# A change to a kernel

A Trainium2 kernel in Tile. Each change is traced through the code before it is run; then its result is given, and at the end why.

## The inputs

From the reference program:

~~~python
kernel_name = 'mk_cond_seq_d2_seqx_r2_6e005e'
~~~

The reference program's inputs, by name, type and shape:

~~~text
x: float32 [2, 2048, 512]
cond_1024: float32 [2, 512]
mask_BxSxSx11_ik0: int32 [2, 2048, 2048, 11]
L0_cond_Wq: float32 [512, 512]
L0_cond_bq: float32 [512]
L0_cond_Wk: float32 [512, 512]
L0_cond_bk: float32 [512]
L0_cond_Wv: float32 [512, 512]
L0_cond_bv: float32 [512]
L0_cond_Wo: float32 [512, 512]
L0_cond_bo: float32 [512]
L0_cond_Wln1: float32 [512, 1024]
L0_cond_bln1: float32 [1024]
L0_cond_Wln2: float32 [512, 1024]
L0_cond_bln2: float32 [1024]
L0_cond_W1: float32 [512, 2048]
L0_cond_b1: float32 [2048]
L0_cond_W2: float32 [2048, 512]
L0_cond_b2: float32 [512]
L1_cond_W_self: float32 [512, 1024]
L1_cond_b_self: float32 [512]
L1_cond_w_bias: float32 [11]
L1_cond_b_bias: float32 []
L1_cond_Wq: float32 [2, 512, 512]
L1_cond_bq: float32 [2, 512]
L1_cond_Wk: float32 [2, 512, 512]
L1_cond_bk: float32 [2, 512]
L1_cond_Wout: float32 [2, 16, 32, 512]
L1_cond_bout: float32 [2, 512]
~~~

## The kernel

This version passes the check below. Parts that the changes do not touch are left out, as marked.

~~~python
import math
from collections import deque
from contextlib import ExitStack, contextmanager
import concourse.bass as bass
import concourse.tile as tile
from concourse import mybir
from concourse.bass import ds, ts
from concourse.masks import make_identity
from concourse._compat import with_exitstack
F32 = mybir.dt.float32
F32R = mybir.dt.float32r
F16 = mybir.dt.float16
BF16 = mybir.dt.bfloat16
I32 = mybir.dt.int32
AF = mybir.ActivationFunctionType
ALU = mybir.AluOpType
AX = mybir.AxisListType
PSUM = bass.MemoryType.PSUM
DRAM = bass.MemoryType.DRAM
P = 128
B, S, D = 2, 2048, 512
KC = D // P
H, HD = 16, 32
NG = H // 4
FF = 2048
NFC = FF // P
NT = S // P
# ... lines 28 to 34 stand in the diff
NR = 4 * M
HC = 6
GR = 36
# ... lines 38 to 54 stand in the diff
    p1, f1 = p0 + 1, f0 + 1
    for s, c in ap.ap:
        if s and s % size == 0:
            p1 += (c - 1) * (s // size)
        else:
            f1 += (c - 1) * s
    f0, f1 = f0 * width, f1 * width
    if t.space == PSUM:
# ... lines 63 to 71 stand in the diff
        self.before = last.all if last is not None else ()
class Order:
    LATENCY = {"PE": dict(PE=0, ACT=230, DVE=290, POOL=270, SP=100),
               "ACT": dict(PE=280, ACT=150, DVE=155, POOL=180, SP=100),
# ... lines 76 to 81 left out
        self.data = 0.0
# ... lines 83 to 85 left out
    def add(self, engine, call, name, args, kw):
# ... lines 87 to 100 left out
        c, op.after = cost(engine, name, outs[0], ins, kw)
        op.cost += c
        op.kind = kind(engine, name, args, ins)
        def wait(other, read=False):
            if other is op:
                return
            if other.engine == engine and not other.after:
                late = self.LATENCY[engine][engine] if read else 0
            else:
                late = self.LATENCY[other.engine][engine] + other.after
            deps[other] = max(deps.get(other, 0), other.cost + late)
        for a, write in [(a, False) for a in ins] + [(a, True) for a in outs]:
# ... lines 113 to 117 left out
            for other in met:
                wait(other, not write)
            if write:
                for box, other in use.reads:
                    if meet(box, r):
                        wait(other)
# ... lines 124 to 128 left out
            if not met:
                for other in use.before:
                    wait(other)
# ... lines 132 to 138 left out
        op.engine, op.calls, op.cost, op.deps, op.start = engine, [], 0, {}, None
# ... lines 140 to 143 left out
    def flush(self):
# ... lines 145 to 147 left out
        def ready(op):
            t = max((d.start + late + (d.wait if late else 0) for d, late in op.deps.items()),
# ... lines 150 to 162 left out
        while len(done) < len(self.ops):
# ... lines 164 to 174 left out
            if op.kind is not None and op.kind != self.kind[e]:
                op.start += SWITCH[e]
                self.kind[e] = op.kind
# ... lines 178 to 186 stand in the diff
                if n.left == 0:
                    ready(n)
        done.sort(key=lambda op: (op.start, op.index))
# ... lines 190 to 196 stand in the diff
AHEAD = 100.0
LAUNCH, DONE = 1000.0, 1800.0
BANK = 2048
SWITCH = {"PE": 40.0, "ACT": 1283.0}
def kind(engine, name, args, ins):
    if engine == "PE":
# ... lines 203 to 214 stand in the diff
    if engine == "PE":
        wide = ins[0].dtype == F32
        return n * 0.4167 * (1 if not wide else 2 if name == "transpose" else 4) + 1, 0.0
    if engine == "ACT":
# ... lines 219 to 222 left out
    fast = name in ("tensor_copy", "tensor_scalar", "memset") and not psum
# ... lines 224 to 226 left out
        self.order, self.name, self.engine = order, name, engine
# ... lines 228 to 232 left out
class Slots:
    def __init__(self, order, pool, plan):
        self.order, self.pool, self.plan, self.turn = order, pool, plan, {}
    def __call__(self, tag, shape, dtype, name):
        ring = self.plan.get(tag, [tag])
        i = self.turn[tag] = self.turn.get(tag, -1) + 1
        slot = ring[i % len(ring)]
        t = self.pool.tile(shape, dtype, name=name, tag=slot)
        self.order.home[t.tensor.name] = slot
        return t
# ... lines 243 to 268 stand in the diff
        "kbd": ["l4", "l5", "l6", "l7"], "kv": ["l8"], "kh": ["m1_0", "m1_1"],
        "x2t": ["vf0", "vf1", "ab0", "ab1"], "oos": ["l0", "l1", "l2", "l3"], "sc": ["v0", "v1", "v2"],
        "rwr": ["v3"], "gar": ["h2"], "gmx": ["mv_0", "mv_1"], "gsm": ["tr_0", "tr_1"], "o": el[2:4],
# ... lines 272 to 278 left out
):
    nc = tc.nc
    const = ctx.enter_context(tc.tile_pool(name="const", bufs=1))
    dram = ctx.enter_context(tc.tile_pool(name="dram", bufs=1, space=DRAM))
    sb_pool = ctx.enter_context(tc.tile_pool(name="slots", bufs=1))
# ... lines 284 to 287 left out
    T, V, A, G, Q = (Engine(order, n, e) for n, e in (
        ("PE", nc.tensor), ("DVE", nc.vector), ("ACT", nc.scalar), ("POOL", nc.gpsimd),
        ("SP", nc.sync)))
    sb = Slots(order, sb_pool, places())
    bank = Slots(order, ps_pool, {"st": ["st0", "st1"], "ph": ["mx0", "mx1", "av"],
                                  "pg": ["mx0", "mx1", "av"]})
    def fixed(shape, name, dtype=F32):
        return const.tile(shape, dtype, name=name, tag=name)
    def load(t, src):
        Q.dma_start(out=t, in_=src)
        return t
    def copy(eng, dst, src):
        if eng is A:
            A.copy(dst, src)
        elif eng is G:
            G.tensor_scalar(dst, src, 1.0, 0.0, ALU.mult, ALU.add)
        else:
            V.tensor_copy(dst, src)
    def split(hi, lo, src, eh, el):
        copy(eh, hi, src)
        el.tensor_tensor(lo, src, hi.bitcast(F32), ALU.subtract)
    def mm3(acc, lh, ll, rh, rl, start, stop):
        T.matmul(acc, lhsT=lh, rhs=rh, start=start, stop=False)
        T.matmul(acc, lhsT=lh, rhs=rl, start=False, stop=False)
        T.matmul(acc, lhsT=ll, rhs=rh, start=False, stop=stop)
    kpf = lambda w: w.rearrange("(k p) f -> p k f", p=P)
    eps = fixed([P, 1], "eps")
    G.memset(eps, EPS)
    mods = fixed([P, 2, 2 * KC, B], "mods")
    qb_c = fixed([P, B, KC, 2], "qb_c")
    gsum = fixed([P, B * NT], "gsum")
# ... lines 319 to 333 stand in the diff
        return [load(sb(tag, [P, 2, D], F32, f"x_{b}_{tb}_{i}"),
                     x[b, tb * TB + i * TB // 2:tb * TB + (i + 1) * TB // 2, :]
                     .rearrange("(t p) f -> p t f", p=P)) for i in range(2)]
    order.on = True
    cond_t = load(fixed([P, KC, B], "cond_t"), condT)
    bln = [load(fixed([P, 2 * KC], f"bln{i}"), bc) for i, bc in enumerate((bln1C, bln2C))]
# ... lines 340 to 350 stand in the diff
            T.matmul(pm[:, 0:B], lhsT=w(k), rhs=cond_t[:, k, :], start=(k == 0),
                     stop=(k == KC - 1))
        yield
        V.tensor_scalar(mods[:, i, oc, :], pm[:, 0:B], bln[i][:, oc:oc + 1],
# ... lines 355 to 358 left out
    def up():
        i = n_up[0] = n_up[0] + 1
        i %= 6
        return halves[i // 2][:, i % 2, :] if i < 4 else \
            bank("av" if i == 4 else "misc", [P, TB], F32, f"up_{n_up[0]}")
    def misc():
        n_up[0] += 1
        return bank("misc", [P, TB], F32, f"misc_{n_up[0]}")
# ... lines 367 to 380 stand in the diff
        for i in range(n):
            st = sb("bn", [P, 6], F32, f"st_{name}_{i}")
            V.bn_stats(st, src(i))
            V.bn_aggr(mv[:, i, :], st)
# ... lines 385 to 389 left out
    def norm_block(ps, xt, ln, b, name, hi, lo, tag, stats=None, lows=(V, G)):
# ... lines 391 to 400 left out
        for c in range(KC):
            pt = ps()
            for t in range(4):
                T.transpose(pt[:, ts(t, P)], xt[t // 2][:, t % 2, ts(c, P)], ident)
            hf = sb(tag, [P, TB], F32, f"hf_{name}_{c}")
            A.activation(hf, pt, AF.Identity, bias=mods[:, ln, KC + c, b:b + 1],
# ... lines 407 to 420 stand in the diff
                side.popleft()()
        def product(operands):
            pp = ps()
# ... lines 424 to 431 left out
        def finish_q(g, pp, dst):
            o2 = sb("qk2", [P, 2, TB], F32R, f"q2_{b}_{tb}_{g}")
            A.activation(o2[:, 0, :], pp, AF.Identity, bias=bq_c[:, g:g + 1])
            V.scalar_tensor_tensor(o2[:, 1, :], pp, bq_c[:, g:g + 1],
                                   o2[:, 0, :].bitcast(F32), ALU.add, ALU.subtract)
            Q.dma_start(out=dst, in_=o2.bitcast(F32))
        def finish_k(g, pp, dst):
# ... lines 439 to 500 stand in the diff
            finish_v(t, vf)
            yield
        while side:
# ... lines 504 to 515 stand in the diff
                Q.dma_start(out=kst[i][j][3 * HD:KS, a].bitcast(F32), in_=ones)
    hl_p = [fixed([P, 32], f"hl_{i}", F32R) for i in range(2)]
    for i in range(2):
        G.memset(hl_p[i].bitcast(F32), 0.0)
# ... lines 520 to 525 stand in the diff
            Q.dma_start(out=dst[v * HD:(v + 1) * HD], in_=src[part])
    def load_queries(n, j):
        b, h = heads[n]
        put(qst[n % 2][j].bitcast(F32).rearrange("p a t -> p (a t)"),
# ... lines 530 to 546 stand in the diff
        return (0, *first[m]) if m < NU else (m // NU, m % NU // 2, m % 2)
    def pair_scores(m, c):
# ... lines 549 to 558 stand in the diff
        if n not in m2s:
            m2s[n] = sb("m2", [P, NT, 2], F32, f"m2_{n}")
        sums = sb("sums", [P, TB], BF16, f"sums_{m}")
        V.tensor_tensor_reduce(out=sums, in0=mxs.pop((m, 0)), in1=mxs.pop(m), scale=1.0,
                               scalar=-3.4e38, op0=ALU.add, op1=ALU.max,
                               accum_out=m2s[n][:, t, half:half + 1])
# ... lines 565 to 571 stand in the diff
        tr = sb("tr", [P, 32], F32, f"tr_{n}_{j}")
        V.transpose(tr, hl.bitcast(F32))
        rd = row_dram[n % 2 * 2 + j]
        Q.dma_start(out=rd, in_=tr)
        Q.dma_start(out=qst[n % 2][j].bitcast(F32)[3 * HD:KS].rearrange("v i t -> v (i t)")
                    .rearrange("v (j a c) -> v j a c", a=4, c=32),
                    in_=rd.rearrange("(a v j) c -> v j a c", a=4, v=4)[0:2])
    def scores(u):
        n, qb, kp = u // NU, u % NU // 8, u % 8
# ... lines 581 to 604 stand in the diff
    def weigh(u):
        n, qb, kp = u // NU, u % NU // 8, u % 8
        b, h = heads[n]
        g, hh = h // 4, h % 4
        eh, el = es.pop(u)
        if kp == 0:
            avs[0] = bank("av", [P, 4, VC], F32, f"av_{n}_{qb}")
        av = avs[0]
# ... lines 613 to 631 stand in the diff
        Q.dma_start(
            out=o_dram[b][g][ts(qb, TB), ts(hh, HD)].rearrange("(t p) f -> p t f", p=P), in_=o)
# ... lines 634 to 646 stand in the diff
    class Background:
        def __init__(self, steps, pace):
            self.steps, self.pace, self.due, self.n = steps, pace, 0.0, 0
        def step(self):
# ... lines 651 to 658 left out
    def attend(n, work=None):
        for u in range(n * NU, (n + 1) * NU):
# ... lines 661 to 664 left out
            if m < N:
                magnitude(m)
                pair_scores(m, 0)
                if u < NT // 2:
                    largest(m)
                    first_largest(NT + 2 * u)
                    first_largest(NT + 2 * u + 1)
                elif u == NT // 2:
                    largest_rows(0, 1)
                if m + 1 < N:
# ... lines 675 to 686 stand in the diff
            if work is not None:
                order.gate = gates.get(u - 2)
                work.step()
                order.gate = None
    wo = {}
    def output_weights():
# ... lines 693 to 698 stand in the diff
        ng = len(groups)
        def loaded(t):
            i, r = b * NTB + t // 4, ts(t % 4, P)
            ob = sb("ob" + tail, [P, ng, P], F32, f"ob_{b}_{groups[0]}_{t}")
# ... lines 703 to 741 left out
        for fc in range(KC):
# ... lines 743 to 759 left out
    h2 = {}
    def second_norm(ps, i, xtag, tag):
# ... lines 762 to 765 left out
        hi, lo = h2[i] = [], []
# ... lines 767 to 771 left out
    h1 = {}
    first = [(t, a) for t0 in (0, NT // 2) for a in range(2) for t in range(t0, t0 + NT // 2)]
    def first_largest(m):
        pair_scores(m, 1)
# ... lines 776 to 812 stand in the diff
    largest_rows(0, 0)
    scores(0)
# ... lines 815 to 821 stand in the diff
            yield
            for i in range(4):
                st = sb("bn", [P, 6], F32, f"st_b_{tb}_{i}")
                V.bn_stats(st, xt[i // 2][:, i % 2, :])
# ... lines 826 to 829 left out
        for tb in range(NTB):
# ... lines 831 to 835 left out
    work = Background(second_batch(), PACES[0])
    for n in range(half - 2):
        attend(n, work)
    work.rest()
    for n in range(half - 2, half):
        attend(n)
# ... lines 842 to 848 stand in the diff
    for n in range(half, 2 * half - 4):
        attend(n, work)
    work.rest()
# ... lines 852 to 861 stand in the diff
        n_up[0] += 1
        return bank("ph", [P, TB], F32, f"ph_{n_up[0]}")
    pairs = [bank("st", [P, 2, TB], F32, f"pairs_{i}") for i in range(2)]
    po = [pairs[i // 2][:, i % 2, :] for i in range(4)]
    def weight(shape, name):
        return sb("w", shape, F32R, name)
    w1h, w1l, w2h, w2l = [], [], [], []
# ... lines 869 to 878 stand in the diff
                        (w1h[j][:, k2, :], w1l[j][:, k2, :], kpf(W1)[:, k2, ts(j, 2 * P)]),
                        (w2h[j][:, a:a + 1, :], w2l[j][:, a:a + 1, :],
                         W2[ts(2 * j + a, P), :].rearrange("(o p) f -> p o f", o=1))):
                    r = load(sb("wr", list(h_.shape), F32, f"wr_{n}"), src)
# ... lines 883 to 927 left out
    RC = HC * M
    chunks = [(j, min(HC, H - j)) for j in range(0, H, HC)]
    NCH = len(chunks)
# ... lines 931 to 936 left out
    def folded():
# ... lines 938 to 944 left out
        def spill(dst, shape, src, eh, el):
            n_f[0] += 1
            both = sb("fs", [shape[0], 2, *shape[1:]], F32R, f"fs_{n_f[0]}")
            for v in range(2):
                t = both[:, v]
                if v == 0:
                    hi = t
# ... lines 952 to 981 left out
        for fc in range(KC):
# ... lines 983 to 994 left out
        for d in range(2):
# ... lines 996 to 1010 left out
            for b in range(B):
# ... lines 1012 to 1046 left out
                vf = sb("fv", [RC, D], F32, f"vof_{b}_{d}")
# ... lines 1048 to 1075 left out
    b2_b = load(sb("b2", [P, D], F32, "b2_b"), b2.partition_broadcast(P))
# ... lines 1077 to 1083 left out
    for i in range(B * NTB):
        hi, lo = h2.pop(i)
        nxt = second_norm(misc, i + 1, "x1", "hf_m") if i + 1 < B * NTB else None
        held = None
        gs = {}
        def mlp_out(fc):
            g2 = gs.pop(fc)
# ... lines 1091 to 1094 left out
            rt = load(sb("res", [P, D], F32, f"res_{i}_{t}"), x1_dram[i][ts(t, P), :])
            G.tensor_tensor(rt, rt, b2_b, ALU.add)
            return rt
        for fc in range(NFC):
# ... lines 1099 to 1105 left out
            if fc == NFC - 1 and nxt is not None:
                for _ in nxt:
                    pass
            if fc >= 2:
                mlp_out(fc - 2)
            gf = sb("gf", [P, TB], F32, f"gf_{i}_{fc}")
# ... lines 1112 to 1118 stand in the diff
            if i == 0:
                for _ in range(7):
                    next(out_work, None)
# ... lines 1122 to 1129 left out
        res = [residual(t) for t in range(4)]
# ... lines 1131 to 1136 left out
        for j, work in ((0, out_work), (NTB, lab_work), (B * NTB - 2, fold_work),
                        (B * NTB - 1, graph_work)):
# ... lines 1139 to 1165 left out
    rows = sb("w", [4, B, D], F32, "rows")
    for b in range(B):
        Q.dma_start(out=rows[0:1, b, :], in_=cond_dram[b:b + 1])
# ... lines 1169 to 1176 stand in the diff
        oo = sb("oos", [P, 2, 2, M], F32, f"oo2_{i}")
        Q.dma_start(out=oo.rearrange("p o d m -> p (o d m)"), in_=lab_dram[i])
        ga = gars[:, i % 4]
# ... lines 1180 to 1229 left out
        T.matmul(pp, lhsT=ga, rhs=rwr[:, b, :], start=False, stop=False)
# ... lines 1231 to 1238 left out
        Q.dma_start(out=out[b, ts(t, P), :], in_=o)
# ... lines 1240 to 1292 left out
~~~

## The check

Each version is built for the chip and then run in the instruction-level simulator with its race detector on. The run must end, and the outputs must be finite and agree with the reference within bounds. A version can fail by a data race, a semaphore race, a deadlock, NaN or inf, wrong values, a read of memory that it has not written, or a refusal by the build. The simulator fills memory that was never written with NaN and refuses most reads of bytes that still belong to an earlier tile. Tile gives a tile its slot at its first write; tiles of one tag take their slots in the order in which the code first writes them, while other ready work may be reordered; a deadlock over slots is found when the kernel is built.

## Change 1, to the kernel above

~~~diff
--- before.py
+++ after.py
@@ -28,7 +28,7 @@
 TB = 512
 NTB = S // TB
 NU = NTB * NT // 2
-VC = 1 + 3 * HD
+VC = 1 + 2 * HD
 M = 20
 L = 11
 HM = H * M
@@ -38,17 +38,26 @@
 SCALE = 1.0 / math.sqrt(HD)
 TOP = 14 * math.log(2.0) / SCALE
 EPS = 1e-5
-SHARES = (208, 736), (160, 768), (224, 960)
-PACES = 0.9, 0.33, 0.55
+SHARES = 656, 656, 656
+LOW, WEIGH = 6, 8
+PACES = 1.35, 0.33, 0.55
 NEG = 9000000000000000.0
 class Op:
     __slots__ = ("index", "engine", "calls", "kind", "cost", "after", "deps", "left", "next",
                  "start", "wait")
 def region(ap, home):
     t = ap.tensor
-    span = sum((c - 1) * s for s, c in ap.ap) + 1
     if isinstance(t, bass.DRamTensorHandle) or t.space == DRAM:
-        return t.name, (0, 1, ap.offset, ap.offset + span)
+        box, at = [], ap.offset
+        for k in range(len(t.shape)):
+            step = math.prod(t.shape[k + 1:])
+            i, at = divmod(at, step)
+            ext = sum((c - 1) * (s // step) for s, c in ap.ap
+                      if s and s >= step and (k == 0 or s < step * t.shape[k]))
+            box += [i, i + 1 + ext]
+            if i + ext >= t.shape[k]:
+                return t.name, tuple(v for n in t.shape for v in (0, n))
+        return t.name, tuple(box)
     size = math.prod(t.shape[1:])
     width = mybir.dt.size(ap.dtype)
     p0, f0 = divmod(ap.offset, size)
@@ -63,9 +72,9 @@
         return home[t.name], (0, P, f0 // BANK * BANK, -(-f1 // BANK) * BANK)
     return home.get(t.name, t.name), (p0, p1, f0, f1)
 def meet(a, b):
-    return a[0] < b[1] and b[0] < a[1] and a[2] < b[3] and b[2] < a[3]
+    return all(a[i] < b[i + 1] and b[i] < a[i + 1] for i in range(0, len(a), 2))
 def covers(a, b):
-    return a[0] <= b[0] and b[1] <= a[1] and a[2] <= b[2] and b[3] <= a[3]
+    return all(a[i] <= b[i] and b[i + 1] <= a[i + 1] for i in range(0, len(a), 2))
 class Use:
     def __init__(self, tile, last):
         self.tile, self.writes, self.reads, self.all = tile, [], [], set()
@@ -178,9 +187,10 @@
             self.free[e] = op.start + op.cost
             op.wait = 0
             if op.after:
-                begin = op.start + LAUNCH
+                late = 0.0 if e == "SP" else 690.0
+                begin = op.start + LAUNCH + late
                 op.wait = max(0.0, self.data - begin)
-                self.data = max(self.data, begin) + op.after - DONE
+                self.data = max(self.data, begin) + op.after - DONE - late
             done.append(op)
             for n in op.next:
                 n.left -= 1
@@ -190,7 +200,7 @@
         for op in done:
             for call, args, kw in op.calls:
                 ins = call(*args, **kw)
-                if op.after == 0:
+                if op.after == 0 or op.engine != "SP":
                     self.tc.keep_in_program_order(ins)
             op.calls = op.next = op.deps = None
         self.ops = []
@@ -203,12 +213,15 @@
         return ins[0].dtype in (F16, BF16)
     if engine == "ACT" and name == "activation":
         f = args[2]
-        return None if f in (AF.Identity, AF.Abs) else f
+        return None if f in (AF.Identity, AF.Relu, AF.Square) else f
     return None
 def cost(engine, name, out, ins, kw):
     n = math.prod(c for _, c in out.ap[1:])
     if name == "dma_start":
-        return 470.0, DONE + math.prod(c for _, c in out.ap) * mybir.dt.size(out.dtype) / 180
+        size = mybir.dt.size(out.dtype)
+        rate = 360 if out.ap[-1][1] * size >= 512 else 180
+        after = math.prod(c for _, c in out.ap) * size / rate
+        return (470.0, DONE + after) if engine == "SP" else (1040.0, DONE + 690.0 + after)
     pointers = sum(math.prod(c for _, c in a.ap[1:]) == 1 for a in ins) if n > 1 else 0
     n_in = max([n] + [math.prod(c for _, c in a.ap[1:]) for a in ins])
     psum = any(getattr(a.tensor, "space", None) == PSUM for a in ins)
@@ -243,26 +256,29 @@
 def places():
     w = lambda *ranges: [f"w{i}" for a, b in ranges for i in range(a, b)]
     h = lambda *ranges: [f"h{i}" for a, b in ranges for i in range(a, b)]
-    eh, el = [f"eh{i}" for i in range(5)], [f"el{i}" for i in range(4)]
+    eh, el = [f"eh{i}" for i in range(3)], [f"el{i}" for i in range(4)]
+    d = [f"d{i}" for i in range(4)]
     plan = {
-        "raw": w((0, 4), (17, 23)), "wqk": w((7, 9), (11, 13), (0, 4)), "wv": [f"v{i}" for i in range(4)],
-        "x_a": w((30, 32), (28, 30)), "vs_a": w((23, 24), (4, 5)), "hf_a": ["hf", "ab0"],
-        "kf_a": ["h8", "el3"], "hh0": h((0, 4)), "hl0": h((4, 8)), "hh1": eh[0:4],
-        "hl1": eh[4:5] + el[0:3],
-        "e": w((0, 5)), "va": w((17, 23)), "va_rest": ["l4", "l5"], "eh": eh, "el": el,
-        "ab": ["ab0", "ab1"], "sums": ["l0"], "os": ["l1", "l2"],
-        "vs": w((23, 24)), "bias": w((24, 25)), "qk2": w((25, 27)), "u2": w((27, 28)),
-        "wg": w((28, 30)), "x": w((30, 32)), "kf": ["h8"], "uf": ["h9"], "vf": ["vf0", "vf1"],
+        "raw": d, "raw_v": w((17, 19)), "wv": [f"v{i}" for i in range(4)], "wg_a": w((28, 30)),
+        "wg_b": w((17, 21)), "x_a": w((30, 32), (15, 17)), "vs_a": w((23, 25)),
+        "hf_a": ["hf", "ab0"], "kf_a": ["h8", "el3"], "hh0": h((0, 4)), "hl0": h((4, 8)),
+        "hp1": eh[0:3], "hl1": el[0:2], "ones": ["el2"],
+        "squares": ["l0"], "g_c": ["l1"], "g_b": ["l2"], "w2": ["vf0", "hf"], "bnd": ["h9"],
+        "mag": ["el3"], "part": ["w10"],
+        "e": d, "va": w((17, 21)), "va_rest": ["l2", "l3"], "eh": eh + w((24, 25)), "el": el,
+        "ab": ["ab0", "ab1"], "sums": ["l0"], "os": ["l4", "l5"],
+        "vs": w((23, 24)), "bv": ["vf1"], "bo": w((29, 30)), "qk2": w((25, 27)), "u2": ["h9"],
+        "wg": w((28, 30)), "x": w((30, 32)), "kf": ["h8"], "uf": ["l1"], "vf": ["vf0"],
         "m2": ["m2_0", "m2_1"], "m1": ["m1_0", "m1_1"], "tr": ["tr_0", "tr_1"],
         "rec": ["rec_0", "rec_1"], "mv": ["mv_0", "mv_1"], "rstd": ["rstd_0", "rstd_1"],
         "bn": ["bn_0", "bn_1"],
         "wo": [f"v{i}" for i in range(4)], "xr": ["vf0", "vf1"], "ob": ["h8", "h9"],
         "oo2": w((25, 27)), "x1_a": w((30, 32)), "ob_b": ["l9"], "oo2_b": ["v2"],
-        "w": w((23, 24), (27, 32), (17, 20), (13, 17), (5, 7), (9, 11), (24, 27), (7, 9),
-               (11, 13), (20, 23), (0, 5)),
-        "gh": h((0, 4), (8, 9)), "gl": h((4, 8), (9, 10)), "x1": ["v0", "v1"], "hf_m": ["hf", "v3"],
-        "wr": ["ab0", "ab1"] + el[2:4], "gf": eh[0:2], "g2h": eh[2:4], "g2l": el[0:2], "b2": eh[4:5],
-        "res": el[2:4] + ["ab0", "ab1"],
+        "w": w((23, 24), (28, 29), (30, 32), (17, 19), (13, 17), (5, 7), (9, 11), (25, 27),
+               (29, 30), (7, 9), (11, 13), (19, 21), (24, 25)),
+        "w8": d, "gh": h((0, 4), (8, 9)), "gl": h((4, 8), (9, 10)), "x1": ["v0", "v1"],
+        "hf_m": ["hf", "v3"], "wr": ["ab0", "ab1"] + el[2:4], "gf": el[0:2], "g2": eh[0:2],
+        "b2": eh[2:3], "res": el[2:4] + ["ab0", "ab1"],
         "wbl": ["l0"], "ai": ["l1", "vf0", "vf1"], "af": ["l2"], "cv": ["l3"], "lab1": ["l4", "l5", "l6", "l7"],
         "cvt": ["l8"], "oo": ["l9"],
         "fw": ["vf0", "vf1"], "fv": ["ab0", "ab1"], "fs": ["v2"], "mm": ["l0", "l1", "l2", "l3"],
@@ -319,15 +335,17 @@
     x40 = fixed([P, KC, B, M], "x40")
     qk_dram = [[dram.tile([2, D, S], F32, name=f"qk_{b}_{w}", tag=f"qk_{b}_{w}")
                 for w in range(2)] for b in range(B)]
-    ud_dram = [[dram.tile([2, 2, D, TB], F32, name=f"ud_{b}_{j}", tag=f"ud_{b}_{j}")
-                for j in range(NTB // 2)] for b in range(B)]
-    v_dram = [dram.tile([S, H * VC], BF16, name=f"v_{b}", tag=f"v_{b}") for b in range(B)]
+    ud_dram = [dram.tile([2, D, S // 2], F32, name=f"ud_{b}", tag=f"ud_{b}") for b in range(B)]
+    h_dram = [dram.tile([2, KC, P, TB], F32, name=f"h_{tb}", tag=f"h_{tb}") for tb in range(NTB)]
+    v_dram = [dram.tile([S, H * VC], F16, name=f"v_{b}", tag=f"v_{b}") for b in range(B)]
     o_dram = [[dram.tile([S, P], F32, name=f"o_{b}_{g}", tag=f"o_{b}_{g}")
                for g in range(NG)] for b in range(B)]
     x1_dram = [dram.tile([TB, D], F32, name=f"x1_{i}", tag=f"x1_{i}") for i in range(B * NTB)]
     x2_dram = [dram.tile([TB, D], F32, name=f"x2_{i}", tag=f"x2_{i}") for i in range(B * NTB)]
     lab_dram = [dram.tile([P, 4 * M], F32, name=f"lab_{i}", tag=f"lab_{i}") for i in range(B * NT)]
-    w_dram = [dram.tile([2, P, KC, D], F32, name=f"w_{n}", tag=f"w_{n}") for n in range(2)]
+    w_dram = [[dram.tile([P, 2 * KC * P], F32, name=f"w_{n}_{g}", tag=f"w_{n}_{g}")
+               for g in range(NG)] for n in range(2)]
+    vmul_dram = dram.tile([1, D], F32, name="vmul_row", tag="vmul_row")
     cond_dram = dram.tile([B, D], F32, name="cond_row", tag="cond_row")
     row_dram = [dram.tile([P, 32], F32, name=f"row_{n}", tag=f"row_{n}") for n in range(4)]
     def load_x(b, tb, tag):
@@ -340,11 +358,14 @@
     bq_c = load(fixed([P, KC], "bq_c"), bqC)
     bk_c = load(fixed([P, KC], "bk_c"), bkC)
     x_next = load_x(0, 0, "x_a")
-    raw = lambda src, name: [load(sb("raw", [P, 2, D], F32, f"{name}_{i}"), src[:, 2 * i:2 * i + 2, :])
-                             for i in range(2)]
-    w_ln = [raw(kpf(Wln1)[:, :, ts(hf, D)], f"wln_{hf}") for hf in range(2)]
-    w_raw = [raw(kpf(w), f"wraw_{n}") for n, w in enumerate((Wq, Wk, Wv))]
-    bv_b = load(sb("bias", [P, D], F32, "bv_b"), bv.partition_broadcast(P))
+    def raw(src, name):
+        t = load(sb("raw", [P, KC, D], F32, name), kpf(src))
+        return [t[:, 2 * i:2 * i + 2] for i in range(2)]
+    w_ln = [raw(Wln1[:, ts(hf, D)], f"wln_{hf}") for hf in range(2)]
+    w_raw = [raw(w, f"wraw_{n}") for n, w in enumerate((Wq, Wk))]
+    w_raw.append([load(sb("raw_v", [P, 2, D], F32, f"wraw_v{i}"), kpf(Wv)[:, 2 * i:2 * i + 2])
+                  for i in range(2)])
+    bv_b = load(sb("bv", [P, D], F32, "bv_b"), bv.partition_broadcast(P))
     b1_c = load(fixed([P, NFC], "b1_c"), b1C)
     def modulation(i, oc, w, pm):
         for k in range(KC):
@@ -367,14 +388,57 @@
     for oc in range(2 * KC):
         for _ in modulation(0, oc, lambda k: w_ln[oc // KC][k // 2][:, k % 2, ts(oc % KC, P)], up()):
             pass
-    w_qkv = []
-    for n in range(3):
-        parts = [[sb("wv" if n == 2 else "wqk", [P, 2, D], F32R, f"w{n}_{v}_{i}") for i in range(2)]
-                 for v in range(2)]
-        for k in range(KC):
-            split(parts[0][k // 2][:, k % 2], parts[1][k // 2][:, k % 2], w_raw[n][k // 2][:, k % 2],
-                  A, G)
-        w_qkv.append(parts)
+    squares = sb("squares", [P, 2 * KC * B], F32, "squares")
+    V.tensor_tensor(squares, mods[:, 0].rearrange("p o b -> p (o b)"),
+                    mods[:, 0].rearrange("p o b -> p (o b)"), ALU.mult)
+    g_c = sb("g_c", [P, KC], F32, "g_c")
+    V.tensor_reduce(g_c, squares.rearrange("p (u k b) -> p k u b", u=2, b=B), AX.XY, ALU.add)
+    g_b = sb("g_b", [P, KC, P], BF16, "g_b")
+    V.tensor_copy(g_b, g_c.unsqueeze(2).to_broadcast([P, KC, P]))
+    bound = up()
+    for i in range(2):
+        w2 = sb("w2", [P, 2, D], BF16, f"wv2_{i}")
+        A.activation(w2, w_raw[2][i], AF.Square)
+        for k in range(2):
+            T.matmul(bound, lhsT=g_b[:, 2 * i + k, :], rhs=w2[:, k, :], start=(i + k == 0),
+                     stop=(i + k == 2))
+    bnd = sb("bnd", [P, D], F32, "bnd")
+    A.activation(bnd, bound, AF.Sqrt, scale=1024.0)
+    mag = sb("mag", [P, D], F32, "mag")
+    V.scalar_tensor_tensor(mag, bv_b, -1.0, bv_b, ALU.mult, ALU.max)
+    V.tensor_tensor(bnd, bnd, mag, ALU.add)
+    V.tensor_scalar(bnd, bnd, 2.0 ** -40, None, ALU.max)
+    part = sb("part", [P, 2, D], I32, "part")
+    V.tensor_scalar(part[:, 0], bnd.bitcast(I32), 0x7F800000, None, ALU.bitwise_and)
+    V.tensor_scalar(part[:, 1], bnd.bitcast(I32), 0x7F800000, 0x7F800000, ALU.bitwise_xor,
+                    ALU.bitwise_and)
+    V.tensor_scalar(mag, part[:, 0].bitcast(F32), 2.0 ** -14, None, ALU.mult)
+    Q.dma_start(out=vmul_dram, in_=mag[0:1])
+    vmul = load(fixed([P, KC], "vmul"), vmul_dram.rearrange("o (g p) -> p (o g)", p=P))
+    V.tensor_scalar(bnd, part[:, 1].bitcast(F32), 2.0 ** 13, None, ALU.mult)
+    V.tensor_tensor(bv_b, bv_b, bnd, ALU.mult)
+    for i in range(2):
+        V.tensor_tensor(w_raw[2][i], w_raw[2][i], bnd.unsqueeze(1).to_broadcast([P, 2, D]), ALU.mult)
+    def split_weights(n, g, tag):
+        t = sb(tag, [P, 2, KC, P], F32R, f"w{n}_{g}")
+        for i in range(2):
+            k2 = slice(2 * i, 2 * i + 2)
+            split(t[:, 0, k2], t[:, 1, k2], w_raw[n][i][:, :, ts(g, P)], A, G)
+        return t
+    def store_weights(n, g, t):
+        Q.dma_start(out=w_dram[n][g], in_=t.bitcast(F32).rearrange("p v k c -> p (v k c)"))
+    w_first = [split_weights(n, 0, "wg_a") for n in range(2)]
+    w_v = [[sb("wv", [P, 2, D], F32R, f"wv_{v}_{i}") for i in range(2)] for v in range(2)]
+    for k in range(KC):
+        split(w_v[0][k // 2][:, k % 2], w_v[1][k // 2][:, k % 2], w_raw[2][k // 2][:, k % 2], A, G)
+    def later_weights():
+        for n in range(2):
+            store_weights(n, 0, w_first[n])
+            yield
+        for g in range(1, NG):
+            for n in range(2):
+                store_weights(n, g, split_weights(n, g, "wg_b"))
+                yield
     def statistics(src, n, name, mv=None, rs=None):
         mv = sb("mv", [P, n, 2], F32, f"mv_{name}") if mv is None else mv
         rs = sb("rstd", [P, n], F32, f"rs_{name}") if rs is None else rs
@@ -407,14 +471,29 @@
                          scale=mods[:, ln, c, b:b + 1])
             split(hi(c), lo(c), hf, V, lows[c % 2])
             yield HOLD if c == 0 else None
+    def features(b, tb, p, name):
+        if p:
+            f = [sb("hp1", [P, 2, TB], F32R, f"hp_{b}_{tb}_{i}") for i in range(3)]
+            f = [t[:, i] for t in f for i in range(2)]
+            f += [sb("hl1", [P, TB], F32R, f"hl_{b}_{tb}_{i}") for i in range(2)]
+            return f[0:KC], f[KC:]
+        return [[sb(f"h{v}{p}", [P, TB], F32R, f"h{v}_{b}_{tb}_{c}{name}") for c in range(KC)]
+                for v in "hl"]
     def first_norm(b, tb, ps, xt, fast, to, stats=None):
-        p = tb % 2 if fast else 0
-        to[b, tb] = [[sb(f"h{v}{p}", [P, TB], F32R, f"h{v}_{b}_{tb}_{c}") for c in range(KC)]
-                     for v in "hl"]
+        to[b, tb] = features(b, tb, tb % 2 if fast else 0, "")
         hi, lo = to[b, tb]
         yield from norm_block(ps, xt, 0, b, f"a{b}_{tb}", lambda c: hi[c], lambda c: lo[c],
                               "hf_a" if fast else "hf", stats)
-    def project(b, tb, ps, hi, lo, fast, then=None):
+        if fast:
+            for v in range(2):
+                for c in range(KC):
+                    Q.dma_start(out=h_dram[tb][v, c], in_=to[b, tb][v][c].bitcast(F32))
+    def reload(tb, to, name):
+        to[0, tb] = features(0, tb, 0, name)
+        for c in range(KC):
+            for v in range(2):
+                Q.dma_start(out=to[0, tb][v][c].bitcast(F32), in_=h_dram[tb][v, c])
+    def project(b, tb, ps, hi, lo, fast, groups=range(NG), values=True):
         side = deque()
         def aside():
             if side:
@@ -439,62 +518,51 @@
             kf = sb("kf_a" if fast else "kf", [P, TB], F32, f"kf_{b}_{tb}_{g}")
             A.activation(kf, pp, AF.Identity, bias=bk_c[:, g:g + 1])
             o2 = sb("qk2", [P, 2, TB], F32R, f"k2_{b}_{tb}_{g}")
-            uf = sb("uf", [P, 2, TB // 2], F32, f"uf_{b}_{tb}_{g}")
-            u2 = sb("u2", [P, 2, 2, TB // 2], F32R, f"u2_{b}_{tb}_{g}")
+            uf = sb("uf", [P, TB // 2], F32, f"uf_{b}_{tb}_{g}")
+            u2 = sb("u2", [P, 2, TB // 2], F32R, f"u2_{b}_{tb}_{g}")
             def one():
                 split(o2[:, 0, :], o2[:, 1, :], kf, V, V)
                 Q.dma_start(out=dst, in_=o2.bitcast(F32))
             def two():
-                for v, op in enumerate((ALU.add, ALU.subtract)):
-                    (V if fast else G).tensor_tensor(uf[:, v, :], kf[:, 0:TB // 2],
-                                                     kf[:, TB // 2:TB], op)
+                (V if fast else G).tensor_tensor(uf, kf[:, TB // 2:TB], kf[:, 0:TB // 2],
+                                                 ALU.subtract)
             def three():
                 copy(V, u2[:, 0], uf)
             def four():
-                G.tensor_tensor(u2[:, 1], uf, u2[:, 0].bitcast(F32), ALU.subtract)
-                for v in range(2):
-                    Q.dma_start(
-                        out=ud_dram[b][tb // 2][v][:, ts(g, P), ts(tb % 2, TB // 2)]
-                        .rearrange("c p t -> p c t"), in_=u2[:, v].bitcast(F32))
+                (V if fast else G).tensor_tensor(u2[:, 1], uf, u2[:, 0].bitcast(F32), ALU.subtract)
+                Q.dma_start(out=ud_dram[b][:, ts(g, P), ts(tb, TB // 2)]
+                            .rearrange("v p t -> p v t"), in_=u2.bitcast(F32))
             side.extend((one, two, three, four))
-        for g in range(NG):
+        for g in groups:
             for w in range(2):
                 if fast:
-                    wgh, wgl = ([h[:, k % 2, ts(g, P)] for k in range(KC) for h in [part[k // 2]]]
-                                for part in w_qkv[w])
+                    wg = w_first[w]
                 else:
                     wg = sb("wg", [P, 2, KC, P], F32R, f"wg_{b}_{tb}_{g}_{w}")
-                    for v in range(2):
-                        Q.dma_start(out=wg[:, v].bitcast(F32), in_=w_dram[w][v][:, :, ts(g, P)])
-                    wgh, wgl = ([wg[:, v, k, :] for k in range(KC)] for v in range(2))
+                    Q.dma_start(out=wg.bitcast(F32).rearrange("p v k c -> p (v k c)"),
+                                in_=w_dram[w][g])
+                wgh, wgl = ([wg[:, v, k, :] for k in range(KC)] for v in range(2))
                 for pp in product(lambda k: (wgh[k], wgl[k], hi[k], lo[k])):
                     yield
                 dst = qk_dram[b][w][:, ts(g, P), ts(tb, TB)].rearrange("v p t -> p v t")
                 (finish_k if w else finish_q)(g, pp, dst)
                 yield
-        if then is not None:
-            while side:
-                aside()
-            then()
         def finish_v(t, vf):
-            vs = sb("vs_a" if fast else "vs", [P, H, VC], BF16, f"vs_{b}_{tb}_{t}")
+            vs = sb("vs_a" if fast else "vs", [P, H, VC], F16, f"vs_{b}_{tb}_{t}")
             v3 = vf.rearrange("p (h d) -> p h d", d=HD)
-            def part(n):
-                to = vs[:, :, 1 + n * HD:1 + (n + 1) * HD]
-                copy(A if n < 2 or not fast else V, to, v3)
-                if n == 0:
-                    G.memset(vs[:, :, 0:1], 1.0)
-                if n < 2:
-                    (V if fast and n else G).tensor_tensor(v3, v3, to, ALU.subtract)
-                else:
-                    Q.dma_start(out=v_dram[b][tb * TB + t * P:tb * TB + (t + 1) * P, :],
-                                in_=vs.rearrange("p h c -> p (h c)"))
-            for n in range(3):
-                side.append(lambda n=n: part(n))
-        for t in range(4):
+            def high():
+                copy(A, vs[:, :, 1:1 + HD], v3)
+                G.memset(vs[:, :, 0:1], 1.0)
+            def low():
+                (V if fast else G).tensor_tensor(vs[:, :, 1 + HD:VC], v3, vs[:, :, 1:1 + HD],
+                                                 ALU.subtract)
+                Q.dma_start(out=v_dram[b][tb * TB + t * P:tb * TB + (t + 1) * P, :],
+                            in_=vs.rearrange("p h c -> p (h c)"))
+            side.extend((high, low))
+        for t in range(4 if values else 0):
             for pp in product(lambda k: (hi[k][:, ts(t, P)], lo[k][:, ts(t, P)],
-                                         w_qkv[2][0][k // 2][:, k % 2, :],
-                                         w_qkv[2][1][k // 2][:, k % 2, :])):
+                                         w_v[0][k // 2][:, k % 2, :],
+                                         w_v[1][k // 2][:, k % 2, :])):
                 yield
             vf = sb("vf", [P, D], F32, f"vf_{b}_{tb}_{t}")
             V.tensor_tensor(vf, pp, bv_b, ALU.add)
@@ -504,12 +572,15 @@
             aside()
             yield
     KS = 3 * HD + 2
-    kst, qst, ust = [None, None], [None, None], [None, None]
+    VT = 7
+    kst, qst, ust = [None] * 3, [None, None], [None, None]
     def stacks(i):
-        for s, n, name in ((kst, KS, "kst"), (qst, KS, "qst"), (ust, 3 * HD, "ust")):
-            s[i] = [sb(f"w{dict(kst=5, qst=9, ust=13)[name] + 2 * i + j}", [n, 2, TB], F32R,
-                       f"{name}_{i}_{j}") for j in range(2)]
-        ones = sb("uf", [2, TB], F32, f"ones_{i}")
+        at = ((5, 6), (7, 8), (15, 16))[i]
+        kst[i] = [sb(f"w{n}", [KS, 2, TB], F32R, f"kst_{i}_{n}") for n in at]
+        if i < 2:
+            qst[i] = [sb(f"w{9 + 2 * i + j}", [KS, 2, TB], F32R, f"qst_{i}_{j}") for j in range(2)]
+            ust[i] = sb(f"w{13 + i}", [3 * HD, 2, TB], F32R, f"ust_{i}")
+        ones = sb("ones", [2, TB], F32, f"ones_{i}")
         G.memset(ones, 1.0)
         for j in range(2):
             for a in range(2):
@@ -520,6 +591,7 @@
     heads = [(b, h) for b in range(B) for h in range(H)]
     N = len(heads) * NU
     gates = {}
+    pe = {}
     va, m2s, sts, es, avs, mxs = {}, {}, {}, {}, {}, {}
     def put(dst, src, low):
         for v, part in enumerate((0, 1, 0) if low == 1 else (0, 0, 1)):
@@ -530,17 +602,17 @@
             qk_dram[b][0][:, ts(h, HD), ts(j, 2 * TB)], 2)
     def load_keys(n, j):
         b, h = heads[n]
-        put(kst[n % 2][j].bitcast(F32).rearrange("p a t -> p (a t)"),
+        put(kst[n % 3][j].bitcast(F32).rearrange("p a t -> p (a t)"),
             qk_dram[b][1][:, ts(h, HD), ts(j, 2 * TB)], 1)
-    def load_sums(n, j):
+    def load_differences(n, j, both=False):
         b, h = heads[n]
-        put(ust[n % 2][j].bitcast(F32), ud_dram[b][j][:, :, ts(h, HD), :]
-            .rearrange("v c p t -> v p c t"), 1)
+        t = slice(j * TB, (j + 1 + both) * TB)
+        put(ust[n % 2].bitcast(F32).rearrange("p j t -> p (j t)")[:, t], ud_dram[b][:, ts(h, HD), t], 1)
     def load_values(b, g):
-        va[b, g] = [sb("va" if i < 3 else "va_rest", [P, min(5, NT - 5 * i), 4 * VC], BF16,
-                       f"va_{b}_{g}_{i}") for i in range(4)]
+        va[b, g] = [sb("va" if i < 2 else "va_rest", [P, min(VT, NT - VT * i), 4 * VC], F16,
+                       f"va_{b}_{g}_{i}") for i in range(-(-NT // VT))]
         for i, t in enumerate(va[b, g]):
-            r = slice(5 * i * P, min(5 * i + 5, NT) * P)
+            r = slice(VT * i * P, min(VT * i + VT, NT) * P)
             Q.dma_start(out=t, in_=v_dram[b][r, g * 4 * VC:(g + 1) * 4 * VC]
                         .rearrange("(t p) c -> p t c", p=P))
     def piece(m):
@@ -549,10 +621,11 @@
         n, t, half = piece(m)
         mxs[m, c] = bank(f"mx{c}", [P, TB], F32, f"mx{c}_{m}")
         T.matmul(mxs[m, c], lhsT=qst[n % 2][t // 8][0:3 * HD, t % 8 // 4, ts(t % 4, P)],
-                 rhs=ust[n % 2][half][:, c], start=True, stop=True)
+                 rhs=ust[n % 2][:, half] if c else kst[n % 3][half][0:3 * HD, :, 0:TB // 2],
+                 start=True, stop=True)
     def magnitude(m):
         ab = sb("ab", [P, TB], F32, f"ab_{m}")
-        A.activation(ab, mxs.pop((m, 1)), AF.Abs)
+        A.activation(ab, mxs.pop((m, 1)), AF.Relu)
         mxs[m] = ab
     def largest(m):
         n, t, half = piece(m)
@@ -565,7 +638,7 @@
     def largest_rows(n, j):
         m1 = sb("m1", [P, 8], F32, f"m1_{n}_{j}")
         V.tensor_reduce(m1, m2s[n][:, j * 8:(j + 1) * 8, :], AX.X, ALU.max)
-        V.tensor_scalar(m1, m1, -0.5, TOP, ALU.mult, ALU.add)
+        V.tensor_scalar(m1, m1, -1.0, TOP, ALU.mult, ALU.add)
         hl = hl_p[j]
         V.tensor_copy(hl[:, 0:8], m1)
         V.tensor_tensor(hl[:, 8:16], m1, hl[:, 0:8].bitcast(F32), ALU.subtract)
@@ -581,24 +654,25 @@
         st = sts[u] = bank("st", [P, 2, TB], F32, f"st_{u}")
         for a in range(2):
             kt = 2 * kp + a
-            T.matmul(st[:, a, :], lhsT=kst[n % 2][kt // 8][:, kt % 8 // 4, ts(kt % 4, P)],
+            T.matmul(st[:, a, :], lhsT=kst[n % 3][kt // 8][:, kt % 8 // 4, ts(kt % 4, P)],
                      rhs=qst[n % 2][qb // 2][:, qb % 2], start=True, stop=True)
     def shares(u):
         return SHARES[0 if u < (H - 2) * NU else 1 if u < N - NU else 2]
     def exponents(u):
-        e = es[u] = sb("e", [P, 2 * TB], F32, f"e_{u}")
+        if u % 2 == 0:
+            pe[u // 2] = sb("e", [P, 2, 2 * TB], F32, f"e_{u}")
+        e = es[u] = pe[u // 2][:, u % 2]
         gates[u] = A.activation(e, sts.pop(u).rearrange("p a q -> p (a q)"), AF.Exp, scale=SCALE)
-    def high_parts(u):
-        e = es[u]
-        eh = sb("eh", [P, 2 * TB], F16, f"eh_{u}")
-        ca = shares(u)[0]
-        copy(A, eh[:, 0:ca], e[:, 0:ca])
-        copy(G, eh[:, ca:], e[:, ca:])
-        es[u] = e, eh
+    def high_parts(p):
+        e = pe.pop(p)
+        eh = sb("eh", [P, 2, 2 * TB], F16, f"eh_{p}")
+        G.dma_start(out=eh, in_=e)
+        for a in range(2):
+            es[2 * p + a] = e[:, a], eh[:, a]
     def low_parts(u):
         e, eh = es[u]
         el = sb("el", [P, 2 * TB], F16, f"el_{u}")
-        cd = shares(u)[1]
+        cd = shares(u)
         G.tensor_tensor(el[:, cd:], e[:, cd:], eh[:, cd:], ALU.subtract)
         V.tensor_tensor(el[:, 0:cd], e[:, 0:cd], eh[:, 0:cd], ALU.subtract)
         es[u] = eh, el
@@ -613,19 +687,19 @@
         with order.together("PE"):
             for a in range(2):
                 kt = 2 * kp + a
-                v = va[b, g][kt // 5][:, kt % 5, hh * VC:(hh + 1) * VC]
+                v = va[b, g][kt // VT][:, kt % VT, hh * VC:(hh + 1) * VC]
                 for q in range(4):
                     qs = slice(a * TB + q * P, a * TB + (q + 1) * P)
                     T.matmul(av[:, q, :], lhsT=eh[:, qs], rhs=v,
                              start=(kp == 0 and a == 0 and q == 0), stop=False,
                              skip_group_check=True)
-                    T.matmul(av[:, q, 0:1 + 2 * HD], lhsT=el[:, qs], rhs=v[:, 0:1 + 2 * HD],
+                    T.matmul(av[:, q, 0:1 + HD], lhsT=el[:, qs], rhs=v[:, 0:1 + HD],
                              start=False, stop=(kp == 7 and a == 1 and q == 3),
                              skip_group_check=True)
         if kp < 7:
             return
         o = sb("os", [P, 4, HD], F32, f"os_{n}_{qb}")
-        V.tensor_reduce(o, av[:, :, 1:VC].rearrange("p q (v d) -> p q d v", v=3), AX.X, ALU.add)
+        V.tensor_reduce(o, av[:, :, 1:VC].rearrange("p q (v d) -> p q d v", v=2), AX.X, ALU.add)
         rec = sb("rec", [P, 4], F32, f"rec_{n}_{qb}")
         V.reciprocal(rec, av[:, :, 0])
         V.tensor_tensor(o, o, rec.unsqueeze(2).to_broadcast([P, 4, HD]), ALU.mult)
@@ -634,13 +708,12 @@
     def loads(u):
         n, i = u // NU, u % NU
         if n + 2 < len(heads):
-            for j in range(2):
-                if i == 16 * j + 3:
-                    load_sums(n + 2, j)
-                if i == 16 * j + 15:
-                    load_queries(n + 2, j)
-        if 0 < n < len(heads) - 1 and i in (0, 2):
-            load_keys(n + 1, i // 2)
+            if i == 9:
+                load_differences(n + 2, 0, both=True)
+            if i in (1, 5):
+                load_keys(n + 2, i // 4)
+            if i in (15, 31):
+                load_queries(n + 2, i // 16)
         if n % 4 == 3 and n + 1 < len(heads) and i == 1:
             b, h = heads[n + 1]
             load_values(b, h // 4)
@@ -675,12 +748,12 @@
                     pair_scores(m + 1, 1)
                 if u >= NT // 2:
                     largest(m)
-            if u >= 1:
-                high_parts(u - 1)
-            if u >= 2:
-                low_parts(u - 2)
-            if u >= 4:
-                weigh(u - 4)
+            if u % 2 == 0 and u:
+                high_parts(u // 2 - 1)
+            if u >= LOW:
+                low_parts(u - LOW)
+            if u >= WEIGH:
+                weigh(u - WEIGH)
             if m < N and i in (NU // 2 - 1, NU - 1):
                 largest_rows(n + 1, i // (NU // 2))
             loads(u)
@@ -693,6 +766,7 @@
         for g in range(NG):
             t = wo[g] = sb("wo", [P, 2, D], F32R, f"wo_{g}")
             r = load(sb("xr", [P, D], F32, f"wo_raw_{g}"), Wo[ts(g, P), :])
+            G.tensor_scalar(r, r, vmul[:, g:g + 1], None, ALU.mult)
             split(t[:, 0], t[:, 1], r, G, G)
             yield
     def output(ps, b, groups, bo_b, tail=""):
@@ -776,37 +850,38 @@
         pair_scores(m, 0)
         magnitude(m)
         largest(m)
-    def early():
-        stacks(0)
-        for f in (load_sums, load_queries, load_keys):
-            f(0, 0)
-    def late():
-        for f in (load_sums, load_queries, load_keys):
-            f(0, 1)
-        stacks(1)
-        for f in (load_sums, load_queries, load_keys):
-            for j in range(2):
-                f(1, j)
-    def and_next(work, beside, every):
+    def early(j):
+        for n in range(2):
+            for f in (load_differences, load_queries, load_keys):
+                f(n, j)
+    def beside(work, others, every):
         for i, _ in enumerate(work):
             if i % every == every - 1:
-                next(beside, None)
-        for _ in beside:
-            pass
-    and_next(first_norm(0, 0, up, x_next, True, h1), iter(()), 1)
+                for other in others:
+                    next(other, None)
+        for other in others:
+            for _ in other:
+                pass
+    def norm(tb):
+        return first_norm(0, tb, up, load_x(0, tb, "x_a"), True, h1)
+    def some(tb, groups, values):
+        return project(0, tb, up, *h1[0, tb], True, groups, values)
+    beside(first_norm(0, 0, up, x_next, True, h1), (), 1)
+    weights = later_weights()
     for tb in range(NTB):
-        more = tb + 1 < NTB
-        beside = first_norm(0, tb + 1, up, load_x(0, tb + 1, "x_a"), True, h1) if more else iter(())
-        and_next(project(0, tb, up, *h1.pop((0, tb)), True, {1: early, 3: late}.get(tb)), beside, 6)
+        beside(some(tb, (0,), False), (), 1)
         if tb == 0:
-            for n in range(2):
-                for v in range(2):
-                    for i in range(2):
-                        Q.dma_start(out=w_dram[n][v][:, 2 * i:2 * i + 2, :],
-                                    in_=w_qkv[n][v][i].bitcast(F32))
+            for i in range(2):
+                stacks(i)
+        if tb % 2:
+            early(tb // 2)
+        beside(some(tb, (), True), (norm(tb + 1),) if tb + 1 < NTB else (), 2)
+        for _ in range(2):
+            next(weights, None)
         if tb == 2:
             for m in range(NT // 2):
                 first_largest(m)
+    stacks(2)
     load_values(0, 0)
     for m in range(NT // 2, NT):
         first_largest(m)
@@ -815,7 +890,14 @@
     scores(1)
     pair_scores(NU, 1)
     half = len(heads) // 2
+    def first_rest():
+        for groups in ((1,), (2, 3)):
+            for tb in range(NTB):
+                reload(tb, h1, f"_{groups[0]}")
+                yield
+                yield from project(0, tb, misc, *h1.pop((0, tb)), False, groups, False)
     def second_batch():
+        yield from first_rest()
         mv, rs = fixed([P, NT, 2], "mv_all"), fixed([P, NT], "rs_all")
         for tb in range(NTB):
             xt = load_x(1, tb, "x")
@@ -842,7 +924,7 @@
     def first_output():
         yield from later_setup(misc)
         yield from output_weights()
-        bo_b = first_output.bo_b = load(sb("bias", [P, D], F32, "bo_b"), bo.partition_broadcast(P))
+        bo_b = first_output.bo_b = load(sb("bo", [P, D], F32, "bo_b"), bo.partition_broadcast(P))
         yield from output(misc, 0, range(NG), bo_b)
         yield from second_norm(misc, 0, "x1_a", "hf")
     work = Background(first_output(), PACES[1])
@@ -852,10 +934,10 @@
     work = Background(output(misc, 1, range(NG - 1), first_output.bo_b), PACES[2])
     for n in range(2 * half - 4, 2 * half):
         attend(n, work)
-    high_parts(N - 1)
-    low_parts(N - 2)
-    low_parts(N - 1)
-    for u in range(N - 4, N):
+    high_parts(N // 2 - 1)
+    for u in range(N - WEIGH, N):
+        if u + WEIGH - LOW < N:
+            low_parts(u + WEIGH - LOW)
         weigh(u)
     work.rest()
     def ps_h():
@@ -869,10 +951,16 @@
     def mlp_weights():
         n = 0
         for j in range(NFC // 2):
-            w1h.append(weight([P, KC, 2 * P], f"w1h_{j}"))
-            w1l.append(weight([P, KC, 2 * P], f"w1l_{j}"))
-            w2h.append(weight([P, 2, D], f"w2h_{j}"))
-            w2l.append(weight([P, 2, D], f"w2l_{j}"))
+            if j < NFC // 2 - 2:
+                w1 = [weight([P, KC, 2 * P], f"w1_{v}_{j}") for v in range(2)]
+                w2 = [weight([P, 2, D], f"w2_{v}_{j}") for v in range(2)]
+            else:
+                t = sb("w8", [P, 2, KC, 2 * P], F32R, f"w1_{j}")
+                w1 = [t[:, v] for v in range(2)]
+                t = sb("w8", [P, 2, 2, D], F32R, f"w2_{j}")
+                w2 = [t[:, v] for v in range(2)]
+            for to, w in ((w1h, w1[0]), (w1l, w1[1]), (w2h, w2[0]), (w2l, w2[1])):
+                to.append(w)
             for a in range(2):
                 k2 = slice(2 * a, 2 * a + 2)
                 for h_, l_, src in (
@@ -1112,7 +1200,8 @@
             order.gate = last_exp
             last_gelu = A.activation(gf, ph, AF.Gelu, bias=b1_c[:, fc:fc + 1])
             order.gate = None
-            g2 = gs[fc] = [sb(f"g2{v}", [P, TB], F32R, f"g2{v}_{i}_{fc}") for v in "hl"]
+            t = sb("g2", [P, 2, TB], F32R, f"g2_{i}_{fc}")
+            g2 = gs[fc] = t[:, 0], t[:, 1]
             split(g2[0], g2[1], gf, V, V)
             if nxt is not None and held is None:
                 held = next(nxt, None)
@@ -1169,8 +1258,12 @@
         Q.dma_start(out=rows[1:4, b, :], in_=brows)
     V.tensor_copy(rwr[0:4], rows)
     V.tensor_tensor(rwr[32:36], rows, rwr[0:4].bitcast(F32), ALU.subtract)
-    x2h = [weight([P, 2, KC, P], f"x2h_{i}") for i in range(4)]
-    wtt = [weight([RC, 2, NCH, P], f"wtt_{i}") for i in range(4)]
+    x2h, wtt = [], []
+    for i in range(2):
+        t = sb("w8", [P, 2, 2, KC, P], F32R, f"x2h_{i}")
+        x2h += [t[:, j] for j in range(2)]
+        t = sb("w8", [RC, 2, 2, NCH, P], F32R, f"wtt_{i}")
+        wtt += [t[:, j] for j in range(2)]
     def graph_load(i):
         b, t = i // NT, i % NT
         x2t = load(sb("x2t", [P, D], F32, f"x2_{i}"), x2_dram[i // 4][ts(i % 4, P), :])
~~~

### Trace

1. Hunks in order.
 - Constants: VC 97 to 65, one share per phase, LOW=6, WEIGH=8, new paces.
 - `region`/`meet`/`covers`: DRAM boxes of any rank.
 - Cost model, `flush`: POOL DMAs stay in program order.
 - `places`: d0–d3 (8 KiB) for "raw", "e" and "w8"; pairs in eh; new "va", "bv", "bo", "u2", "w".
 - DRAM: `ud_dram`, `h_dram`, F16 `v_dram`, `w_dram` per group, `vmul_dram`.
 - Setup: a bound on V, power-of-two scaling of Wv and bv, `later_weights`.
 - `features`, `reload`, `project` by groups, F16 V in two parts.
 - Stacks: three key stacks, one difference stack per head.
 - Row maximum by `Relu`; exponent pairs with a cast DMA.
 - Loop offsets, first batch, tail, MLP weights, graph weights.

2. DRAM boxes. `vmul_dram` is [1,512], read with steps 1 (128) and 128 (4). For k=0 no stride of extent reaches 512, giving [0,1]. For k=1 the extent is 127+384=511, giving [0,512]. The box meets the writer's. A merged access that overruns a dimension falls to `if i + ext >= t.shape[k]` and becomes the whole tensor. Closed: the boxes do not lose bytes.

3. Scaling of V. Does the exponent arithmetic cancel? `part[:, 0]` keeps the exponent, value 2^(E-127). `part[:, 1]` is exponent 255-E, value 2^(128-E). V is multiplied by 2^(128-E)·2^13 = 2^14/2^(E-127); `vmul` is 2^(E-127)·2^-14. The product is 1, and `G.tensor_scalar(r, r, vmul[:, g:g+1], None, ALU.mult)` applies it to Wo rows g·128+p, the order in which `vmul` is loaded. |v| stays under about 2·2^14 = 32768, below F16's 65504. By Cauchy, sqrt(512)(a+c) ≤ sqrt(1024(a²+c²)), which justifies `scale=1024.0`. The floor 2^-40 keeps E at least 87. The Trainium skill says that bit-mode immediates are raw 32-bit patterns and bits pass unconverted, so the masks are meaningful.

4. The bound matmul has i+k = 0,1,1,2: start on the first only, stop on the last only. Both operands are BF16, and `g_b` repeats one column 128 times, so all rows hold the sum. `w2` uses vf0 and hf before `vf` or `hf_a`; `bnd` (h9) ends before `u2`; `part` (w10) ends before `qst`. Closed.

5. Row maximum. max(k1,k2) = k1 + relu(k2-k1). `uf` is the second 256 columns minus the first; `ud_dram` column tb·256+t. For half j, `ust[:, j]` holds blocks 2j and 2j+1; `kst[..][half][0:3 * HD, :, 0:TB // 2]` walks (a,t) over the first 256 of the same blocks: 512 columns in the same order. The factor moves from -0.5 to -1.0 accordingly. The operand has free dims [2,256] against an output of [512]; whether the builder asks for equal ranks is not printed. The element counts agree and the partition step is one row.

6. Stack reuse. `load_keys(n + 2)` writes kst[(n+2)%3], last used by head n-1, whose scores are already issued at i=1. `load_differences(n+2)` at i=9 writes ust[n%2]. For head 0, does `first_largest(NT + 2*u)` still read ust[0]? It ends at u=7 with m=31. Closed by `if i == 9`. Queries at i=15 replace half 0 after qb 0 and 1 have been scored. The three `kst` pairs w5–w8 and w15–w16: `x_a` also owns w15, w16, but `stacks(2)` comes after the last norm.

7. Exponent rings. Pair p of "e" is written at u=2p, 2p+1; `high_parts(p)` runs at u=2p+2; the last reader is `low_parts(2p+1)` at u=2p+7; pair p+4 is written at u=2p+8. Four slots suffice. Eh pair p is written at 2p+2 and read by `weigh(2p+1)` at 2p+9; pair p+4 is written at 2p+10. An el tile is written at u+6, read at u+8, and its slot written again at u+10. Tail: the loop ends at low N-7; `low_parts(u + 2)` covers N-6 to N-1 and each precedes its `weigh`. The cast DMA is issued from G; the Trainium skill allows a dtype cast only on the GpSimd queue, so the operand is legal. No G instruction reads its result without Tile's dependency.

8. F16 accumulation. av is [P,4,65] F32, 1040 bytes in one bank. Only kp=0, a=0, q=0 starts; the other columns find clear bits and overwrite, as the skill's PSUM page gives for one `first_mm` per bank. The low product writes columns 0:33, a subset already written by eh. The reduce takes 1:65 as v=2 by 32. Values: VT=7 gives tiles of 7, 7, 2 rows; 7·260·2 = 3640 bytes in a 4 KiB slot.

9. `project` slots. `vf` drops to vf0 alone. `side` holds two parts per tile; the old form needed three per product with two slots. The product lines that call `aside` are left out; the old single-slot `kf` with four parts and the old triple parts both imply several calls per product. No printed line shows two parts outliving a product.

10. Delayed groups. Group 1 heads (4–7) are now written by `first_rest`. Could head 4's load precede them in program order and read unwritten DRAM? `load_keys(4, 0)` is at u=65, after about 65·1.35 = 87 steps; keys half 1 at u=69, about 93; differences at u=73, about 98. Group 1 costs four times: one reload yield, two products plus two yields, and leftover side steps. The yields per product are left out. The pace rise, 448·(1.35-0.9), is about 202 steps for 24 products and 8 reloads, near 7 per product including its own yield; group 1 is then about 60 to 76 steps. Group 2 is needed at n=6 (259 steps) and group 3 at n=10. `work.rest()` comes before head 14, which loads head 16. This holds with margin, on an inferred count.

11. h and weights. `first_norm` stores all eight tiles to `h_dram[tb]`, and `beside` exhausts it. `later_weights` yields eight times, and two per tb over four tb reaches all; g=1..3 and g=0 are stored before `first_rest`. d2 and d3 (Wq, Wk) are finished before "e" wraps onto them; `raw_v` in w17, w18 is split before "wg_b". `hp1` gives six halves plus two `hl1` tiles, eight in all.

12. MLP slots. "w" has 1+1+2+2+4+2+2+2+1+2+2+2+1 = 24 slots; six j times 4 = 24. j=6,7 take d0–d3. `g2` pops fc-2 before allocating, so two slots hold. x2h (8 KiB) and wtt (6 KiB) take d0–d3 after the MLP loop's printed lines.

13. Space. w0–w4, w21, w22, w27 leave: 32 KiB. d adds 32 KiB; eh0–2 add 6 KiB and eh3, eh4 remove 4 KiB. The net is about +2 KiB; the total is not printed, so it cannot close exactly.

14. Weighing. No printed line yields a certain fault. The riskiest new access is the load of head 4 from group 1 rows written by background steps; `PACES = 1.35` against u=65 closes it on the estimate of step 10. Smaller doubts are the 3-D moving operand, the strided `vmul` load and the 2 KiB of space. The forecast is a pass.

Verdict before the run: it passes the check (chance of passing: 71 in 100).

### Result

The version deadlocked.

~~~text
DeadlockException: Deadlock detected!
Tile hh_0_1_0_1_611 (needed by I-11529, InstDMACopy from kernel.py::202) is waiting for a slot of tag 'h0' of pool 'slots' (bufs=1); all of that tag's slots are held by hh_0_0_0_1_442.
Tile hl_0_1_0_1_615 (needed by I-11547, InstDMACopy from kernel.py::202) is waiting for a slot of tag 'h4' of pool 'slots' (bufs=1); all of that tag's slots are held by hl_0_0_0_1_446.
Tile hh_0_1_1_1_612 (needed by I-11572, InstDMACopy from kernel.py::202) is waiting for a slot of tag 'h1' of pool 'slots' (bufs=1); all of that tag's slots are held by hh_0_0_1_1_443.
Tile hl_0_1_1_1_616 (needed by I-11576, InstDMACopy from kernel.py::202) is waiting for a slot of tag 'h5' of pool 'slots' (bufs=1); all of that tag's slots are held by hl_0_0_1_1_447.
Tile hh_0_1_2_1_613 (needed by I-11581, InstDMACopy from kernel.py::202) is waiting for a slot of tag 'h2' of pool 'slots' (bufs=1); all of that tag's slots are held by hh_0_0_2_1_444.
Tile hl_0_1_2_1_617 (needed by I-11589, InstDMACopy from kernel.py::202) is waiting for a slot of tag 'h6' of pool 'slots' (bufs=1); all of that tag's slots are held by hl_0_0_2_1_448.
Tile hh_0_1_3_1_614 (needed by I-11591, InstDMACopy from kernel.py::202) is waiting for a slot of tag 'h3' of pool 'slots' (bufs=1); all of that tag's slots are held by hh_0_0_3_1_445.
Tile hl_0_1_3_1_618 (needed by I-11594, InstDMACopy from kernel.py::202) is waiting for a slot of tag 'h7' of pool 'slots' (bufs=1); all of that tag's slots are held by hl_0_0_3_1_449.
Tile wg_0_1_1_0_629 (needed by I-11609, InstDMACopy from kernel.py::202) is waiting for a slot of tag 'w28' of pool 'slots' (bufs=1); all of that tag's slots are held by wg_0_0_1_0_463.
Tile wg_0_1_1_1_669 (needed by I-11729, InstDMACopy from kernel.py::202) is waiting for a slot of tag 'w29' of pool 'slots' (bufs=1); all of that tag's slots are held by wg_0_0_1_1_538.
[cut]
~~~

## Trying a fix

The message, which is cut, has `hh_0_1_0_1_611` waiting for `h0`, held by `hh_0_0_0_1_442`, and `wg_0_1_1_0_629` waiting for `w28`, held by `wg_0_0_1_0_463`: the first block's matmuls never finish. The likely root is a tag collision. `places` gains the key `"w8": d`, while `stacks(1)` calls `sb(f"w{n}")` for n = 7, 8. `Slots` looks up "w8" and puts `kst_1_8` in d0, not in slot w8. It is a key stack, read throughout attention. `exponents(0)` must first write its "e" tile in d0, so it waits for reads that come later; st0 stays full, `scores(2)` cannot run, and PE stops. The repair must give the wide ring a tag that names no slot, at its key and all four users. No other stack tag is a plan key; "w2" is one, but no printed call uses it as a slot.

~~~diff
--- before.py
+++ after.py
@@ -277,5 +277,5 @@
         "w": w((23, 24), (28, 29), (30, 32), (17, 19), (13, 17), (5, 7), (9, 11), (25, 27),
                (29, 30), (7, 9), (11, 13), (19, 21), (24, 25)),
-        "w8": d, "gh": h((0, 4), (8, 9)), "gl": h((4, 8), (9, 10)), "x1": ["v0", "v1"],
+        "wide": d, "gh": h((0, 4), (8, 9)), "gl": h((4, 8), (9, 10)), "x1": ["v0", "v1"],
         "hf_m": ["hf", "v3"], "wr": ["ab0", "ab1"] + el[2:4], "gf": el[0:2], "g2": eh[0:2],
         "b2": eh[2:3], "res": el[2:4] + ["ab0", "ab1"],
@@ -956,7 +956,7 @@
                 w2 = [weight([P, 2, D], f"w2_{v}_{j}") for v in range(2)]
             else:
-                t = sb("w8", [P, 2, KC, 2 * P], F32R, f"w1_{j}")
+                t = sb("wide", [P, 2, KC, 2 * P], F32R, f"w1_{j}")
                 w1 = [t[:, v] for v in range(2)]
-                t = sb("w8", [P, 2, 2, D], F32R, f"w2_{j}")
+                t = sb("wide", [P, 2, 2, D], F32R, f"w2_{j}")
                 w2 = [t[:, v] for v in range(2)]
             for to, w in ((w1h, w1[0]), (w1l, w1[1]), (w2h, w2[0]), (w2l, w2[1])):
@@ -1261,7 +1261,7 @@
     x2h, wtt = [], []
     for i in range(2):
-        t = sb("w8", [P, 2, 2, KC, P], F32R, f"x2h_{i}")
+        t = sb("wide", [P, 2, 2, KC, P], F32R, f"x2h_{i}")
         x2h += [t[:, j] for j in range(2)]
-        t = sb("w8", [RC, 2, 2, NCH, P], F32R, f"wtt_{i}")
+        t = sb("wide", [RC, 2, 2, NCH, P], F32R, f"wtt_{i}")
         wtt += [t[:, j] for j in range(2)]
     def graph_load(i):
~~~

The second key stack gets the real slot w8, so d0 is free for the first exponent pair. Slot w8 already belongs to the "w" ring, so no slot is added. The four MLP tiles fill d0 to d3 and the four graph tiles follow in the same order. What remains is what the deadlock hid: the single `vf` slot against the left-out calls of `aside`, the background pace before head 4 and the numerics. A pass is likelier than not. Chance of passing: 72 in 100.

The patched version passed the check.

The run confirms the tag collision and the rename, which went in as one patch; the patched version was not run on a chip. It cures the fault: `kst_1_8` gets slot w8 again and `e_0` gets d0. No wait is added, and nothing of the change is given up. The try's "The repair must give the wide ring a tag that names no slot" is too strict: giving `stacks` another slot name would end the collision too. A name outside the plan would add a 4 KiB slot, though, and the space total is not printed; a name inside it would have to be free for as long as the key stack is read. "No other stack tag is a plan key" holds for the printed entries; part of `places` is left out.

## Why change 1 failed

The rule is in the printed lookup `self.plan.get(tag, [tag])`: a tag that is a plan key goes to that key's ring, and only a tag without a key is its own slot. Lists inside the plan are not looked up again, so the "w" ring still reached the real w8. Before the change the stacks also asked for w8 by name; that was safe because no printed plan key had that name.

On a chip. The build stops while the instructions are being ordered, so no program exists and nothing reaches a chip.

The trace in hindsight. Step 6 went wrong first: "The three `kst` pairs w5–w8 and w15–w16" took the tag for the slot without passing `"w8"` through `self.plan.get(tag, [tag])`. Step 1 had listed "w8" as a tag over d0–d3, and the lookup is printed, so comparing the new key with `sb(f"w{n}", ...)` would have shown the clash.

Step 7, "Four slots suffice", counted only the `e` tiles; d0 had a second, long-lived owner. Step 11 checked d2 and d3 and not d0. Step 12, "j=6,7 take d0–d3", is also off in order for the failing version: `kst_1_8` uses turn 0 of that ring, so the four tiles would start at d1. Step 14 found no certain fault, although this one is. The doubts it names did not cause the failure: the patched version keeps those lines.

To carry over. When a change adds a tag to a slot plan, compare the new key with every slot name that code requests directly, including names built by an f-string, and resolve each through the lookup before counting a ring's owners.
